# A change to a kernel

A Trainium2 kernel in raw Bass. Each change is traced through the code before it is run; then its result is given, and at the end why.

## The inputs

From the reference program:

~~~python
kernel_name = 'mk_sandwich_d1_jaxref_r8_cf1b76'
~~~

The reference program's inputs, by name, type and shape:

~~~text
L0_attn_x: float32 [16, 256, 256]
L0_attn_W_Q: float32 [16, 256, 128]
L0_attn_W_K: float32 [16, 256, 128]
L0_attn_W_V: float32 [16, 256, 128]
L0_attn_W_O: float32 [16, 128, 256]
L0_attn_b_Q: float32 [16, 128]
L0_attn_b_K: float32 [16, 128]
L0_attn_b_V: float32 [16, 128]
L0_attn_b_O: float32 [256]
L0_ffn_gate_W_packed: int32 [2048, 128]
L0_ffn_gate_scales: float32 [2048, 8]
L0_ffn_up_W_packed: int32 [2048, 128]
L0_ffn_up_scales: float32 [2048, 8]
L0_ffn_down_W_packed: int32 [256, 1024]
L0_ffn_down_scales: float32 [256, 64]
~~~

## The kernel

This version passes the check below. Parts that the changes do not touch are left out, as marked.

~~~python
import concourse.bass as bass
from concourse import mybir
from contextlib import ExitStack
F32 = mybir.dt.float32
F32R = mybir.dt.float32r
I32 = mybir.dt.int32
F16 = mybir.dt.float16
ALU = mybir.AluOpType
ACT = mybir.ActivationFunctionType
P = 128
D = 256
KT = D // P
HEADS = 16
E = 128
SEQ = 256
CHUNK = 512
TT = CHUNK // P
TOKENS = 16 * SEQ
NCH = TOKENS // CHUNK
HG = 4
EPS = 1e-5
MASKED = -100000.0 * float(E) ** 0.5
SCALE = float(E) ** -0.5
MLP = 2048
NT = MLP // P
BLK = 32
PIECES = 3 * NT
GELU_C = 0.7978845608028654
GELU_A = 0.044715
def both(a, b, h):
    return (a, h), (b, h if a == "q" else h + 1)
PAIRS = [both("q", "k", 0), both("q", "k", 1), both("v", "v", 0), both("v", "v", 2),
# ... lines 33 to 39 stand in the diff
def piece_of_step(n):
    c, j = n // HEADS, n % HEADS
    if c and j in W4_SLOTS:
# ... lines 43 to 54 stand in the diff
        self.sem, self.value = sem, value
    def add(self, ins, by=1):
        ins.then_inc(self.sem, by)
        self.value += by
        return self.value
def split_count(kind, h):
    return 1 + [(kind, h) in pair for pair in PAIRS].index(True)
STEPS_ALL = NCH * HEADS
def step_plan(n):
    last = STEPS_ALL - 1
    if n == last:
        return [("gu", 0), ("T", n), ("out", n - 3), ("z", n - 2), ("pT", n - 1), ("gu", 1)]
# ... lines 67 to 72 stand in the diff
    if n > 2:
        plan += [("out", n - 3)]
    if n % HEADS == HEADS - 2:
# ... lines 76 to 85 stand in the diff
        plan = step_plan(n)
        if n > 1 and ("scores", n + 1) in plan:
            plan.remove(("z", n - 2))
            plan.insert(plan.index(("scores", n + 1)) + 1, ("z", n - 2))
        yield from ((n, kind, m) for kind, m in plan)
FULLS = ("q", "k", "v", "z", "xT")
LAST_Z = ("z", STEPS_ALL - 1)
def whole(kind, m):
    return kind == "v" and m % 2 == 1
def full_key(n, kind, m):
    if kind == "xT":
        return (kind, n // HEADS + 1, m)
    if kind == "v":
        return (kind, n // HG, m)
    return (kind, m)
def full_places():
    place = {("xT", 0, 0): 0, ("xT", 0, 1): 1, ("q", 0): 2, ("k", 0): 3}
    gates, late, at = {}, [], len(place)
    for n, kind, m in STEPS:
        if kind == "gu" and m < 2:
            gates[m] = at
            at += 1
        elif kind in FULLS:
            key = full_key(n, kind, m)
            if kind == "z" and n == STEPS_ALL:
                at = place["z", m - 1] + FB
# ... lines 112 to 120 left out
def bank_of(key):
    return PLACE[key] % FB
def nth(key):
    return ORDER[PLACE[key]] + 1
def split(key):
    return SPLITS[PLACE[key]] + 1
def copied(key):
    return COPIES[PLACE[key]] + 1
class Memory:
    def __init__(self, nc, ctx):
        def sb(name, shape, dt=F32):
            return ctx.enter_context(nc.sbuf_tensor(name, shape, dt))
        self.ident = sb("ident", [P, P])
        self.power = sb("power", [P, TT])
# ... lines 135 to 141 left out
        self.w4_all = [big[:, s, :].rearrange("p (n r e) -> p n r e", r=2, e=P) for s in range(2)]
        self.wo_p = [sb(f"wo_{s}", [P, HEADS, D], F32R) for s in ("hi", "lo")]
        self.raw = sb("w_raw", [P, RAW, 2, D])
        self.bias_q = sb("bias_q", [P, HEADS])
        self.bias_k = sb("bias_k", [P, HEADS])
        self.bias_v = sb("bias_v", [P, HEADS])
        self.bias_o = sb("bias_o", [P, D])
        self.x_in = sb("x_in", [P, TT, D])
        self.x_res = sb("x_res", [P, TT, D])
        self.stream = sb("stream", [P, TT, D])
        self.xnT = [sb(f"xnT_{s}", [P, KT, CHUNK], F32R) for s in ("hi", "lo")]
        self.qT = [[sb(f"qT{i}_{s}", [P, 2, P], F32R) for s in ("hi", "lo")] for i in range(2)]
        self.kT = [[sb(f"kT{i}_{s}", [P, CHUNK], F32R) for s in ("hi", "lo")] for i in range(2)]
        self.q_early = [sb(f"q_early{i}", [P, 2, P]) for i in range(2)]
        self.k_early = [sb(f"k_early{i}", [P, 2, P]) for i in range(2)]
        self.v = [sb(f"v_{s}", [P, TT // 2, HG * E], F32R) for s in ("hi", "lo")]
# ... lines 158 to 160 left out
        self.pT = [sb(f"pT_{s}", [P, 2, 2, P], F32R) for s in ("hi", "lo")]
        self.turned = sb("turned", [P, 4, 3, 2, 32])
        self.back = [sb(f"back{i}", [P, 4, 3, 2, 32]) for i in range(2)]
        self.zT = [sb(f"zT_{s}", [P, CHUNK], F32R) for s in ("hi", "lo")]
        self.nmax = [[sb(f"nmax{i}{b}", [P, 2]) for b in range(2)] for i in range(2)]
        self.sums = [sb(f"sums{i}", [P, 4]) for i in range(2)]
        self.rsum = [sb(f"rsum{i}", [P, 4]) for i in range(2)]
# ... lines 168 to 172 left out
        self.stats = sb("stats", [P, TT, 6])
        self.mv = sb("mv", [P, TT, 2])
        self.var_eps = sb("var_eps", [P, TT])
        self.rstd = sb("rstd", [P, TT])
# ... lines 177 to 183 left out
        self.fbank = [bank(f"fbank{i}", [P, 512]) for i in range(FB)]
        self.ubank = [bank(f"ubank{i}", [P, 512]) for i in range(UB)]
        self.obank = [bank(f"obank{i}", [P, 2, D]) for i in range(2)]
        self.gbank = [*(self.fbank[GATES[i] % FB] for i in range(2)), self.fbank[bank_of(LAST_Z)]]
        self.hbank = [self.ubank[(2 * STEPS_ALL - UB + i) % UB] for i in range(3)]
    def parts_of(self, pair):
        (kind, h), _ = pair
# ... lines 191 to 195 left out
class Signals:
    def __init__(self, nc, ctx):
        def sem(name):
            return ctx.enter_context(nc.semaphore(name))
# ... lines 200 to 202 left out
        self.bias = sem("bias_loaded")
        self.const = sem("const_ready")
        self.words = sem("words_loaded")
        self.spread = sem("words_spread")
        self.w4 = sem("w4_dequantised")
        self.w4_hi = sem("w4_hi")
# ... lines 209 to 214 stand in the diff
        self.stored = sem("x1_stored")
        self.var = sem("variance_ready")
        self.rstd = sem("rstd_ready")
        self.xn = sem("xn_ready")
        self.full = sem("full_ready")
        self.hi = sem("full_hi")
        self.lo = sem("full_lo")
        self.late = sem("v_late_copied")
        self.scores = sem("scores_ready")
        self.masked = sem("masked_ready")
        self.exp = sem("exp_ready")
        self.rsum = sem("sums_inverted")
# ... lines 227 to 236 left out
        self.xT = sem("x1nT_ready")
# ... lines 238 to 240 left out
        self.up = sem("up_ready")
        self.sq = sem("square_ready")
        self.arg = sem("tanh_argument_ready")
        self.tanh = sem("tanh_ready")
        self.inter = sem("inter_ready")
        self.iT_hi = sem("inter_hi")
# ... lines 247 to 267 stand in the diff
        return [("down", j)] + ahead
    return ahead + [("down", j)]
MLP_STEPS = [(c, j, kind, m) for c in range(NCH) for j in range(NT) for kind, m in mlp_plan(c, j)]
def slot(n):
    c, m = n // NT, n % NT
    if c == 0 and m < 4:
# ... lines 274 to 305 stand in the diff
        sp.dma_start(mem.words[:], words_v[:, n * P:(n + 1) * P]).then_inc(s.words, 16)
        sp.dma_start(mem.scale[:], scales_v[:, n * P:(n + 1) * P].unsqueeze(1).broadcast_to(
            [P // 16, 16, P])).then_inc(s.words, 16)
    def w4_store(n):
# ... lines 310 to 329 stand in the diff
            bq, bk, bv, bo = biases
# ... lines 331 to 345 stand in the diff
        if done is not None:
# ... lines 347 to 369 stand in the diff
        if c < NCH - 1:
# ... lines 371 to 383 stand in the diff
        if bias is None:
            return act.activation(dst, bank, ACT.Copy)
        return act.activation(dst, bank, ACT.Identity, bias=bias)
    def queries(n, i, bank, bias):
        by_half = bank.rearrange("p (b r e) -> p b r e", r=2, e=P)
        full(n, mem.qT[i][0][:], by_half[:, :, 1, :], bias)
        act.activation(mem.q_early[i][:], by_half[:, :, 0, :], ACT.Identity,
                       bias=bias).then_inc(s.hi, 1)
    def keys(n, i, bank, bias):
        by_half = bank.rearrange("p (b r e) -> p b r e", r=2, e=P)
        full(n, mem.kT[i][0][:], bank, bias)
        act.activation(mem.k_early[i][:], by_half[:, :, 0, :], ACT.Identity,
                       bias=bias).then_inc(s.hi, 1)
    def exps(u, i, b):
        act.wait_ge(s.masked, u + 1)
        pr, nmax, sums = mem.probs[b], mem.nmax[i][b], mem.sums[i][:, 2 * b:2 * b + 2]
        act.activation(pr[:, 0:P], pr[:, 0:P], ACT.Exp, bias=nmax[:, 0:1],
                       scale=-1.0, accum_out=sums[:, 0:1])
        act.activation(pr[:, P:384], pr[:, P:384], ACT.Exp, bias=nmax[:, 1:2],
                       scale=-1.0, accum_out=sums[:, 1:2]).then_inc(s.exp, 1)
    def w4_hi(n):
        act.wait_ge(s.w4, n + 1)
        if n:
            act.wait_ge(s.w4_stored, n * 32)
        act.activation(mem.w4_hi[:], mem.w4[:], ACT.Copy).then_inc(s.w4_hi, 1)
# ... lines 409 to 414 left out
                       scale=GELU_C * GELU_A).then_inc(s.tanh, 1)
    def inter_hi(n, j):
        act.wait_ge(s.inter, n + 1)
        act.activation(mem.iT[j % 4][0], mem.act_v[j % 2], ACT.Copy).then_inc(s.iT_hi, 1)
    def weights_hi(n):
# ... lines 420 to 435 stand in the diff
            key = full_key(n, kind, m)
            count, bank = nth(key), mem.fbank[bank_of(key)][:]
            if kind == "q":
                queries(count, h % 2, bank, mem.bias_q[:, h:h + 1])
            elif kind == "k":
                keys(count, h % 2, bank, mem.bias_k[:, h:h + 1])
                for pair in pairs_of_step(n):
                    weights_hi(pair)
# ... lines 444 to 446 left out
            elif whole(kind, m):
                full(count, mem.v_late[:, m // 2, :], bank).then_inc(s.late, 1)
            elif kind == "v":
                full(count, mem.v[0][:, m // 2, :], bank).then_inc(s.hi, 1)
            elif kind == "z":
                full(count, mem.zT[0][:], bank, mem.bias_v[:, h:h + 1]).then_inc(s.hi, 1)
            else:
                full(count, mem.xnT[0][:, m, :], bank).then_inc(s.hi, 1)
        elif kind == "pT":
            act.wait_ge(s.back, 64 * (m + 1))
            act.activation(mem.pT[0][:].rearrange("p u b (a j) -> p (u b) a j", j=32),
                           mem.back[m % 2][:, :, 0:2].rearrange("p a u b j -> p (u b) a j"),
                           ACT.Copy).then_inc(s.pT_hi, 1)
        elif kind == "scores":
            for b in range(2):
                exps(2 * m + b, h % 2, b)
        elif kind == "gu":
            square(m, m)
            if m:
                inter_hi(m - 1, m - 1)
            tanh(m, m)
    act.wait_ge(s.w4_stored, PIECES * 32)
    act.wait_ge(s.words, PIECES * 32)
    for c, j, kind, m in MLP_STEPS:
        n = c * NT + m
        if kind == "xT":
            for kt in range(KT):
                act.wait_ge(s.xT, c * KT + kt + 1)
                act.activation(mem.xnT[0][:, kt, :], (mem.gbank, mem.hbank)[kt][0][:],
                               ACT.Copy).then_inc(s.xT_hi, 1)
        elif kind == "gu":
# ... lines 478 to 486 stand in the diff
                ins = act.activation(mem.stream[:, 2 * i:2 * i + 2, :], mem.obank[i][:], ACT.Copy)
            ins.then_inc(s.down_used, 1)
def tensor_program(nc, pe, mem, s):
    def three(out, a, b, start, stop, skip=False):
        nc.tensor.matmul(out, a[0], b[0], start=start, stop=False, skip_group_check=skip)
        nc.tensor.matmul(out, a[0], b[1], start=False, stop=False, skip_group_check=skip)
        return nc.tensor.matmul(out, a[1], b[0], start=False, stop=stop, skip_group_check=skip)
    def bank_free(place):
        before = place - FB
        if before in COPIES:
            pe.wait_ge(s.late, COPIES[before] + 1)
        elif before >= 0:
            pe.wait_ge(s.lo, SPLITS[before] + 1)
    def project(bank, h, which):
        for kt in range(KT):
            last = three(bank[:], [p[:, h, which, kt, :] for p in mem.wqk_p],
                         [p[:, kt, :] for p in mem.xnT], kt == 0, kt == KT - 1)
        last.then_inc(s.full, 1)
    def transpose_x(src, kt, bank):
        for t in range(TT):
            last = nc.tensor.transpose(bank[:, t * P:(t + 1) * P], src[:, t, kt:D:KT], mem.ident[:])
        return last
    def scores(u, i, b):
        bank, o = mem.ubank[u % UB], b * SEQ
        nc.tensor.matmul(bank[:, 0:P], mem.q_early[i][:, b, :], mem.k_early[i][:, b, :],
                         start=True, stop=True)
        three(bank[:, P:384], [p[:, b, :] for p in mem.qT[i]],
              [p[:, o:o + SEQ] for p in mem.kT[i]], True, True).then_inc(s.scores, 1)
# ... lines 515 to 540 stand in the diff
            key = full_key(n, kind, m)
            bank = mem.fbank[bank_of(key)]
            bank_free(PLACE[key])
        if kind in ("q", "k"):
            if kind == "q" and m < HEADS:
                pe.wait_ge(s.w_split, split_count("k", m))
            if kind == "q" and h == 0:
                pe.wait_ge(s.lo, split(("xT", m // HEADS, KT - 1)))
# ... lines 549 to 555 stand in the diff
            if m == 0 and c == 0:
                pe.wait_ge(s.w_split, split_count("v", first + HG - 1))
            for kt in range(KT):
                last = three(bank[:].rearrange("p (h e) -> p h e", h=HG),
                             [p[:, kt, m * P:(m + 1) * P] for p in mem.xnT],
                             [p[:, first:first + HG, kt, :] for p in mem.wv_p],
                             kt == 0, kt == KT - 1)
            last.then_inc(s.full, 1)
        elif kind == "scores":
            pe.wait_ge(s.lo, split(("k", m)))
            for b in range(2):
# ... lines 567 to 569 left out
                scores(u, h % 2, b)
        elif kind == "z":
            if m % HG == 0:
                pe.wait_ge(s.lo, split(("v", m // HG, TT - 2)))
                pe.wait_ge(s.late, copied(("v", m // HG, TT - 1)))
            e0 = (m % HG) * E
# ... lines 576 to 584 left out
            last.then_inc(s.full, 1)
        elif kind == "out":
            pe.wait_ge(s.lo, split(("z", m)))
            if h == 0 and m:
                pe.wait_ge(s.out_used, m // HEADS)
            if m < HEADS:
                pe.wait_ge(s.w_split, split_count("o", m))
            for t in range(TT):
                last = three(mem.obank[t // 2][:, t % 2, :],
                             [p[:, t * P:(t + 1) * P] for p in mem.zT],
                             [p[:, h, :] for p in mem.wo_p],
                             h == 0 and t % 2 == 0, h == HEADS - 1, skip=True)
            if h == HEADS - 1:
                last.then_inc(s.out, 1)
        elif kind == "gu":
            if m == 0:
                pe.wait_ge(s.lo, split(("xT", NCH, KT - 1)))
            if m < 2:
                bank_free(GATES[m])
                pe.wait_ge(s.masked, 2 * STEPS_ALL - 2 + m)
            else:
                pe.wait_ge(s.inter, before_in_slot(m) + 1)
            gate_up(m)
    for c, j, kind, m in MLP_STEPS:
# ... lines 609 to 615 stand in the diff
            ahead = c * NT + m
            if ahead == 4:
                pe.wait_ge(s.lo, split(LAST_Z))
                pe.wait_ge(s.masked, 2 * STEPS_ALL)
            elif m == NT:
                pe.wait_ge(s.xT_lo, c * KT + KT)
            else:
                pe.wait_ge(s.inter, before_in_slot(ahead) + 1)
            gate_up(ahead)
        else:
            pe.wait_ge(s.iT_hi, n + 1)
            pe.wait_ge(s.iT_lo, n + 1)
            if m == 0:
                pe.wait_ge(s.out_used, NCH)
                if c:
# ... lines 631 to 641 stand in the diff
    xn, x_in, x_res = mem.stream, mem.x_in, mem.x_res
    def after(ins):
        chain.add(ins)
        dve.wait_ge(s.dve, chain.value)
    def full(n, dst, hi, bank, bias=None):
        dve.wait_ge(s.hi, n)
        if bias is None:
            ins = dve.tensor_tensor(dst, bank, hi.bitcast(F32), ALU.subtract)
        else:
            ins = dve.scalar_tensor_tensor(dst, bank, bias, hi.bitcast(F32), ALU.add, ALU.subtract)
        ins.then_inc(s.lo, 1)
    def queries(n, i, bank, bias):
        full(n, mem.qT[i][1][:], mem.qT[i][0][:],
             bank.rearrange("p (b r e) -> p b r e", r=2, e=P)[:, :, 1, :], bias)
    def mask_scores(u, i, b):
        bank, pr, nmax = mem.ubank[u % UB], mem.probs[b], mem.nmax[i][b]
        dve.wait_ge(s.scores, u + 1)
        if u >= 2:
            dve.wait_ge(s.turned, u - 1)
        for lo, hi, part, mask in ((0, P, 0, mem.mask[:, P:SEQ]), (P, 384, 1, mem.mask[:])):
            last = dve.tensor_tensor_reduce(
                out=pr[:, lo:hi], in0=bank[:, lo:hi], in1=mask, scale=-SCALE, scalar=3.0e38,
# ... lines 664 to 671 stand in the diff
        after(last)
    def moments():
        for t in range(TT):
            last = dve.bn_aggr(mem.mv[:, t, :], mem.stats[:, t, :])
        last.then_inc(s.var, 1)
    def standardise(dst, src, t):
        for i in (t, t + 1):
            last = dve.tensor_scalar(dst[:, i, :], src[:, i, :], mem.mv[:, i, 0:1],
                                     mem.rstd[:, i:i + 1], ALU.subtract, ALU.mult)
        return last
    def finish_x1(part, c):
        if part in (0, 1):
            stats_of(xn, 2 * part)
        elif part == 2:
            moments()
        elif part in (3, 4):
            dve.wait_ge(s.rstd, x1_norm(c))
# ... lines 689 to 707 stand in the diff
    def spread(n):
        dve.wait_ge(s.words, n * 32 + 32)
        if n:
            dve.wait_ge(s.w4, n)
        after(dve.tensor_scalar(mem.spread[:], mem.words[:], 0xF0, 12, ALU.bitwise_and,
                                ALU.logical_shift_left))
        after(dve.scalar_tensor_tensor(mem.spread[:], mem.words[:], 0xF, mem.spread[:],
# ... lines 715 to 717 left out
        after(dve.tensor_scalar(mem.spread[:], mem.spread[:], 0x70007, 9, ALU.bitwise_and,
# ... lines 719 to 723 left out
    def extra(c, j, place):
        for part in X1_AT.get((j, place), ()) if c else ():
            finish_x1(part, c)
        for part in NEXT_AT.get((j, place), ()):
            norm_next_x(part, c)
        piece = piece_of_step(c * HEADS + j)
        if piece is not None and place == ("end" if j % HG == 1 else "sum"):
            spread(piece)
    def argument(n, j):
        dve.wait_ge(s.sq, n + 1)
        dve.scalar_tensor_tensor(mem.th[j % 2], mem.th[j % 2], 1.0 / GELU_A,
                                 mem.gbank[slot(n)][:], ALU.add, ALU.mult).then_inc(s.arg, 1)
    def gated(n, j):
        dve.wait_ge(s.tanh, n + 1)
        act_v = mem.act_v[j % 2]
        after(dve.scalar_tensor_tensor(act_v, mem.th[j % 2], 1.0, mem.gbank[slot(n)][:],
                                       ALU.add, ALU.mult))
# ... lines 741 to 765 stand in the diff
            key = full_key(n, kind, m)
            if whole(kind, m):
                if m == TT - 1:
                    extra(c, j, "end")
                continue
            count, bank = split(key), mem.fbank[bank_of(key)][:]
            if kind == "q":
                queries(count, h % 2, bank, mem.bias_q[:, h:h + 1])
            elif kind == "k":
                full(count, mem.kT[h % 2][1][:], mem.kT[h % 2][0][:], bank, mem.bias_k[:, h:h + 1])
            elif kind == "v":
                full(count, mem.v[1][:, m // 2, :], mem.v[0][:, m // 2, :], bank)
            elif kind == "z":
                full(count, mem.zT[1][:], mem.zT[0][:], bank, mem.bias_v[:, h:h + 1])
                if n < STEPS_ALL - 1:
                    invert_sums(n + 1, (n + 1) % 2)
                    extra(c, j, "sum")
            else:
                full(count, mem.xnT[1][:, m, :], mem.xnT[0][:, m, :], bank)
        elif kind == "T":
# ... lines 786 to 803 left out
        elif kind == "out" and m == STEPS_ALL - 4:
            dve.wait_ge(s.turned, 2 * STEPS_ALL)
            gated(0, 0)
        elif kind == "out" and h == HEADS - 1:
            dve.wait_ge(s.out, m // HEADS + 1)
            for i in range(2):
                last = dve.tensor_tensor(xn[:, 2 * i:2 * i + 2, :], mem.obank[i][:],
                                         mem.bias_o[:].unsqueeze(1).broadcast_to([P, 2, D]),
                                         ALU.add)
            last.then_inc(s.out_used, 1)
            dve.wait_ge(s.out_used, m // HEADS + 1)
    y = mem.stream
    def finish_y(part, c):
        if part in (0, 1):
            if c:
                dve.wait_ge(s.down_used, c)
            stats_of(y, 2 * part)
            if part == 1:
                moments()
        elif part in (2, 3):
            dve.wait_ge(s.rstd, y_norm(c))
            after(standardise(y, y, 2 * (part - 2)))
        else:
            t = 2 * (part - 4)
# ... lines 828 to 841 stand in the diff
        elif part in (2, 3):
            dve.wait_ge(s.rstd, y_next_norm(c))
            last = standardise(x_in, x_in, 2 * (part - 2))
            if part == 3:
                last.then_inc(s.xn, 1)
    def between(c, j):
        if j < 6:
            finish_y(j, c)
        elif 7 <= j < 11 and c < NCH - 1:
            norm_next_y(j - 7, c)
    for c, j, kind, m in MLP_STEPS:
        n = c * NT + m
        if kind == "xT":
            for kt in range(KT):
                dve.wait_ge(s.xT_hi, c * KT + kt + 1)
                dve.tensor_tensor(mem.xnT[1][:, kt, :], (mem.gbank, mem.hbank)[kt][0][:],
                                  mem.xnT[0][:, kt, :].bitcast(F32),
                                  ALU.subtract).then_inc(s.xT_lo, 1)
        elif kind == "gu":
            argument(n, m)
            if n >= 2:
                dve.wait_ge(s.iT_lo, n - 1)
            gated(n, m)
            if c == 0 and m < 9:
                for part in ((0, 1) if m == 4 else (m - 3,)):
# ... lines 867 to 874 stand in the diff
    pool.memset(mem.power[:], -0.5).then_inc(s.const, 1)
    pool.wait_ge(s.pool, 2)
    pool.affine_select(out=mem.ident[:], in_=mem.ident[:], compare_op=ALU.not_equal, fill=1.0,
                       base=0, pattern=[[-1, P]], channel_multiplier=1).then_inc(s.const, 1)
    pool.affine_select(out=mem.mask[:, P:SEQ], in_=mem.mask[:, P:SEQ], compare_op=ALU.is_ge,
                       fill=MASKED, base=0, pattern=[[-1, P]],
                       channel_multiplier=1).then_inc(s.const, 1)
    pool.wait_ge(s.const, 3)
    chain = Tally(s.pool, 2)
    def roots(count):
        pool.wait_ge(s.var, count)
# ... lines 886 to 891 stand in the diff
            pool.wait_ge(s.w4_stored, n * 32)
        pair = mem.spread[:].bitcast(F16).rearrange("p (w r) -> p r w", r=2)
        chain.add(pool.tensor_scalar(mem.scale[:], mem.scale[:], 16384.0, 1.0, ALU.mult, ALU.mult))
        pool.wait_ge(s.pool, chain.value)
        for r in range(2):
            last = pool.tensor_tensor(mem.w4[:, r, :], pair[:, r, :], mem.scale[:], ALU.mult)
        last.then_inc(s.w4, 1)
    def w4_lo(n):
        pool.wait_ge(s.w4_hi, n + 1)
# ... lines 901 to 908 stand in the diff
                last = pool.tensor_scalar(pr[:, lo:hi], pr[:, lo:hi], mem.rsum[i][:, at:at + 1],
                                          1.0, ALU.mult, ALU.mult)
            last.then_inc(s.probs, 1)
    def weights_lo(n):
        pool.wait_ge(s.w_hi, n + 1)
# ... lines 914 to 920 stand in the diff
        pool.wait_ge(s.iT_hi, n + 1)
        hi, lo = mem.iT[j % 4]
        pool.tensor_tensor(lo, mem.act_v[j % 2], hi.bitcast(F32),
                           ALU.subtract).then_inc(s.iT_lo, 1)
    for n, kind, m in STEPS:
        c, j = n // HEADS, n % HEADS
        if kind == "T":
# ... lines 928 to 930 left out
            piece = piece_of_step(n - 1) if n else None
            if piece is not None:
                scaled(piece)
                w4_lo(piece)
            if c and j == X1_ROOTS:
                roots(x1_norm(c))
            if j == NEXT_ROOTS:
                roots(next_norm(c))
        elif kind == "pT":
            pool.wait_ge(s.pT_hi, m + 1)
            hi, lo = mem.pT
            pool.tensor_tensor(lo[:].rearrange("p u b (a j) -> p (u b) a j", j=32),
                               mem.back[m % 2][:, :, 0:2].rearrange("p a u b j -> p (u b) a j"),
                               hi[:].bitcast(F32).rearrange("p u b (a j) -> p (u b) a j", j=32),
                               ALU.subtract).then_inc(s.pT_lo, 1)
        elif kind == "gu" and m:
            inter_lo(m - 1, m - 1)
    for c, j, kind, m in MLP_STEPS:
        if kind == "gu":
            inter_lo(c * NT + m - 1, m - 1)
            if j == (2 if c == 0 else 1):
                roots(y_norm(c))
# ... lines 953 to 959 stand in the diff
    x1 = nc.dram_tensor("x1_scratch", (TOKENS, D), F32, kind="Internal").ap()
    x1_v = x1.rearrange("(t p) d -> p t d", p=P)
    w4_v = [nc.dram_tensor(f"w4_{s}_scratch", (P, PIECES, 2, P), F32, kind="Internal").ap()
            for s in ("hi", "lo")]
    turned_v = nc.dram_tensor("turned_scratch", (2, 4, 32, 4, 192), F32, kind="Internal").ap()
    with ExitStack() as ctx:
        mem, s = Memory(nc, ctx), Signals(nc, ctx)
        block = ctx.enter_context(nc.Block())
        @block.sync
        def _(sp):
            load_program(sp, mem, s, x_v, w_pairs, (bq, bk, bv, bo), words, scales, w4_v, x1_v,
                         turned_v, out_v)
# ... lines 972 to 983 left out
def kernel(**inputs):
# ... lines 985 to 991 left out
    for kind in "qkv":
# ... lines 993 to 996 left out
    def columns(kind):
        gate, up = (given[f"ffn_{m}_{kind}"].reshape(q, P, 2, -1).transpose(3, 0, 2, 1)
# ... lines 999 to 1020 left out
~~~

## The check

Each version is built for the chip and then run in the instruction-level simulator with its race detector on. The run must end, and the outputs must be finite and agree with the reference within bounds. A version can fail by a data race, a semaphore race, a deadlock, NaN or inf, wrong values, a read of memory that it has not written, or a refusal by the build. The simulator fills memory that was never written with NaN and refuses most reads of bytes that still belong to an earlier tile.

## Change 1, to the kernel above

~~~diff
--- before.py
+++ after.py
@@ -33,7 +33,7 @@
          both("q", "k", 2), both("q", "k", 3)]
 for h in range(0, HEADS - HG, HG):
     PAIRS += [both("o", "o", h), both("q", "k", h + 4), both("q", "k", h + 5), both("o", "o", h + 2),
-              both("v", "v", h + 4), both("v", "v", h + 6), both("q", "k", h + 6),
+              both("q", "k", h + 6), both("v", "v", h + 4), both("v", "v", h + 6),
               both("q", "k", h + 7)]
 PAIRS += [both("o", "o", HEADS - HG), both("o", "o", HEADS - 2)]
 FIRST_PAIRS = 4
@@ -43,12 +43,15 @@
         piece = (c - 1) * len(W4_SLOTS) + W4_SLOTS.index(j)
         return piece if piece < PIECES else None
     return None
+def w4_place(unit):
+    q, r = unit // 3, unit % 3
+    return 4 * q + 2 * r if r < 2 else 2 * NT + 2 * q
 def pairs_of_step(n):
     first = FIRST_PAIRS + 2 * n
     return range(first, min(first + 2, len(PAIRS)))
 RAW = 2
 FB, UB = 3, 3
-W4_SLOTS = [1, 3, 5, 7, 9, 11, 13]
+W4_SLOTS = [1, 3, 5, 7, 9, 11, 13, 15]
 X1_ROOTS, NEXT_ROOTS = 6, 13
 class Tally:
     def __init__(self, sem, value=0):
@@ -67,6 +70,9 @@
     if n == last + 1:
         return [("out", n - 3), ("z", n - 2), ("pT", n - 1), ("gu", 2), ("out", n - 2),
                 ("z", n - 1), ("gu", 3), ("out", n - 1)]
+    values = [("v", t) for t in range(TT)]
+    if n == 0:
+        return [("q", 1), ("k", 1), ("scores", 0), *values, ("T", 0), ("scores", 1)]
     plan = [("q", n + 1), ("k", n + 1), ("T", n)]
     if n % HEADS == HEADS - 2:
         plan += [("xT", 0)]
@@ -76,10 +82,8 @@
         plan += [("xT", 1)]
     if n > 1:
         plan += [("z", n - 2)]
-    if n > 0:
-        plan += [("pT", n - 1)]
-    values = [("v", t) for t in range(TT)] if n % HG == 1 else []
-    return plan + (values + [("scores", n + 1)] if n == 1 else [("scores", n + 1)] + values)
+    plan += [("pT", n - 1), ("scores", n + 1)]
+    return plan + values if n > 1 and n % HG == 1 else plan
 STEPS = [(n, kind, m) for n in range(STEPS_ALL + 1) for kind, m in step_plan(n)]
 def vector_steps():
     for n in range(STEPS_ALL + 1):
@@ -209,6 +213,10 @@
         self.w4_lo = sem("w4_lo")
         self.w4_stored = sem("w4_stored")
         self.w4_all = [sem(f"w4_loaded{q}") for q in range(NT // 2)]
+        self.first_x = [sem(f"first_x_loaded{t}") for t in range(TT)]
+        self.first_xn = sem("first_xn_ready")
+        self.first_xT = sem("first_half_xT_ready")
+        self.first_hi = sem("first_half_xT_hi")
         self.x = sem("x_loaded")
         self.xres = sem("x_res_loaded")
         self.res_used = sem("residual_added")
@@ -247,21 +255,25 @@
         self.iT_lo = sem("inter_lo")
         self.down = sem("down_ready")
         self.down_used = sem("down_evacuated")
+        self.last_down = sem("last_down_ready")
+        self.last_y = sem("last_y_ready")
         self.y = sem("y_ready")
         self.yres = sem("y_res_loaded")
         self.y_stored = sem("y_stored")
 def x1_norm(c):
-    return 2 * c + 1
+    return 2 * c + 2
 def next_norm(c):
-    return 2 * c + 2
+    return 2 * c + 3
 def y_norm(c):
-    return 2 * NCH + 2 * c + (1 if c < NCH else 0)
+    return 2 * NCH + 2 * c + (2 if c < NCH else 1)
 def y_next_norm(c):
-    return 2 * NCH + 2 * c + 2
+    return 2 * NCH + 2 * c + 3
 def mlp_plan(c, j):
     ahead = [("gu", j + 2)] if c < NCH - 1 or j + 2 < NT else []
-    if c == 0 and j < 2:
-        ahead = []
+    if c == 0 and j < 3:
+        ahead = [("gu", 4)] if j == 0 else []
+    if c == NCH - 1 and j >= NT - 4:
+        ahead = [("gu", NT - 2), ("gu", NT - 1)] if j == NT - 4 else []
     if j == NT - 3:
         return ahead + ([("xT", 0)] if c < NCH - 1 else []) + [("down", j)]
     if j == NT - 2:
@@ -274,32 +286,49 @@
         return m % 2
     if c == 0:
         return (m - 2) % 3 if m < NT - 2 else m - NT + 3
+    if n == NCH * NT - 1:
+        return 0
     return 1 if m == NT - 1 else m % 3
 def before_in_slot(n):
     return next((i for i in range(n - 1, -1, -1) if slot(i) == slot(n)), None)
 def load_program(sp, mem, s, x_v, w_pairs, biases, words_v, scales_v, w4_v, x1_v, turned_v, out_v):
+    half = TT // 2
     def chunk(view, c):
         return view[:, c * TT:(c + 1) * TT, :]
-    def load_w4(q):
-        last = (6 * q + 5) // 2
-        sp.wait_ge(s.full, nth(("k", (NCH - 1) * HEADS + min(last, HEADS - 1))))
-        if last >= HEADS:
-            sp.wait_ge(s.full, nth(("v", STEPS_ALL // HG - 1, TT - 1)))
-        sp.wait_ge(s.w4_stored, 32 * (6 * q + 6))
+    def part_of(view, c, i):
+        return view[:, c * TT + i * half:c * TT + (i + 1) * half, :]
+    def load_w4(unit):
+        q, r = unit // 3, unit % 3
+        if r < 2:
+            sp.wait_ge(s.full, nth(("k", (NCH - 1) * HEADS + 2 * q + r)))
+        else:
+            sp.wait_ge(s.full, nth(("v", (NCH - 1) * (HEADS // HG) + (2 * q + 1) // HG, TT - 1)))
+        sp.wait_ge(s.w4_stored, 32 * PIECES)
+        at = w4_place(unit)
         for part in range(2):
-            sp.dma_start(mem.w4_all[part][:, 6 * q:6 * q + 6].bitcast(F32),
-                         w4_v[part][:, 6 * q:6 * q + 6]).then_inc(s.w4_all[q], 16)
+            sp.dma_start(mem.w4_all[part][:, at:at + 2].bitcast(F32),
+                         w4_v[part][:, 2 * unit:2 * unit + 2]).then_inc(s.w4_all[q], 16)
     def load_pair(n):
         if n >= RAW:
             sp.wait_ge(s.w_split, n - RAW + 1)
         sp.dma_start(mem.raw[:, n % RAW], w_pairs[n]).then_inc(s.w[n % RAW], 16)
-    def next_x(c, src):
-        sp.wait_ge(s.xn, c + 1)
-        sp.dma_start(mem.x_in[:], src).then_inc(s.x, 16)
-    def finish(c):
-        sp.wait_ge(s.res_used, c * 2)
-        sp.dma_start(chunk(x1_v, c - 1), mem.stream[:]).then_inc(s.stored, 16)
-        sp.dma_start(mem.x_res[:], chunk(x_v, c)).then_inc(s.xres, 16)
+    def next_x(c, i):
+        if c:
+            sp.wait_ge(s.xn, c)
+        else:
+            sp.wait_ge(s.first_xn, TT)
+        if c == NCH - 1:
+            sp.wait_ge(s.stored, 32 * (NCH - 2))
+        src = part_of(x_v, c + 1, i) if c < NCH - 1 else part_of(x1_v, 0, i)
+        sp.dma_start(mem.x_in[:, i * half:(i + 1) * half], src).then_inc(s.x, 16)
+    def store_x1(c, i):
+        sp.wait_ge(s.res_used, (c - 1) * 2 + i + 1)
+        sp.dma_start(part_of(x1_v, c - 1, i),
+                     mem.stream[:, i * half:(i + 1) * half]).then_inc(s.stored, 16)
+    def load_res(c, i):
+        if c:
+            sp.wait_ge(s.res_used, c * 2)
+        sp.dma_start(mem.x_res[:, i * half:(i + 1) * half], part_of(x_v, c, i)).then_inc(s.xres, 16)
     def w4_load(n):
         if n:
             sp.wait_ge(s.w4, n)
@@ -310,20 +339,23 @@
         sp.wait_ge(s.w4_lo, n + 1)
         for part, src in enumerate((mem.w4_hi[:].bitcast(F32), mem.w4[:])):
             sp.dma_start(w4_v[part][:, n:n + 1], src.unsqueeze(1)).then_inc(s.w4_stored, 16)
-    def send_around(n):
+    def send(n):
         i = n % 2
         sp.wait_ge(s.turned, 2 * n + 2)
         if n >= 2:
             sp.wait_ge(s.back, 64 * (n - 1))
         sp.dma_start(turned_v[i].rearrange("a i k c -> (a i) k c"),
                      mem.turned[:].rearrange("p k u b j -> p k (u b j)")).then_inc(s.sent, 16)
+    def fetch(n):
+        i = n % 2
         if n >= 2:
             sp.wait_ge(s.full, nth(("z", n - 2)))
         sp.wait_ge(s.sent, 16 * (n + 1))
         for k in range(4):
             sp.dma_start(mem.back[i][32 * k:32 * k + 32].rearrange("p a u b j -> p a (u b j)"),
                          turned_v[i][:, :, k].rearrange("a i c -> i a c")).then_inc(s.back, 16)
-    sp.dma_start(mem.x_in[:], chunk(x_v, 0)).then_inc(s.x, 16)
+    for t in range(TT):
+        sp.dma_start(mem.x_in[:, t:t + 1], x_v[:, t:t + 1, :]).then_inc(s.first_x[t], 16)
     for n in range(FIRST_PAIRS):
         load_pair(n)
         if n == 1:
@@ -331,15 +363,14 @@
             for dst, src in ((mem.bias_q, bq), (mem.bias_k, bk), (mem.bias_v, bv)):
                 sp.dma_start(dst[:], src[:, :]).then_inc(s.bias, 16)
             sp.dma_start(mem.bias_o[:], bo.partition_broadcast(P)).then_inc(s.bias, 16)
-    sp.dma_start(mem.x_res[:], chunk(x_v, 0)).then_inc(s.xres, 16)
     for n in pairs_of_step(0):
         load_pair(n)
-    next_x(0, chunk(x_v, 1))
     for n in range(STEPS_ALL):
         c, j = n // HEADS, n % HEADS
-        send_around(n)
+        send(n)
         for pair in pairs_of_step(n + 1):
             load_pair(pair)
+        fetch(n)
         if n == HEADS - 1:
             w4_load(0)
         done = piece_of_step(n - 1) if n else None
@@ -347,23 +378,26 @@
             w4_store(done)
             if done + 1 < PIECES:
                 w4_load(done + 1)
-        if c and j == 10:
-            finish(c)
-            if c == 1:
-                sp.wait_ge(s.stored, 16)
-        if j == 14 and 0 < c + 1 < NCH:
-            next_x(c + 1, chunk(x_v, c + 2) if c + 1 < NCH - 1 else chunk(x1_v, 0))
-        if c == NCH - 1:
-            for q in range(NT // 2):
-                if j == min((6 * q + 5) // 2, HEADS - 2) + 1:
-                    load_w4(q)
+        if j in (3, 5):
+            next_x(c, (j - 3) // 2)
+        elif c and j in (11, 13):
+            store_x1(c, (j - 11) // 2)
+        elif j == 15:
+            load_res(c, 0)
+            if c == NCH - 1:
+                load_res(c, 1)
+        elif c and j == 1:
+            load_res(c - 1, 1)
+        if c == NCH - 1 and j >= 2:
+            load_w4(j - 2)
+    for unit in range(HEADS - 2, PIECES // 2):
+        load_w4(unit)
     def finish_y(c):
         sp.wait_ge(s.y, c + 1)
         dst = chunk(out_v, c - 1) if c else chunk(x1_v, NCH - 1)
         sp.dma_start(dst, mem.stream[:]).then_inc(s.y_stored, 16)
-        if c < NCH:
-            sp.dma_start(mem.x_res[:], chunk(x1_v, c)).then_inc(s.yres, 16)
-    sp.wait_ge(s.stored, 16 * (NCH - 1))
+        sp.dma_start(mem.x_res[:], chunk(x1_v, c)).then_inc(s.yres, 16)
+    sp.wait_ge(s.stored, 32 * (NCH - 1))
     for c in range(NCH):
         if c == NCH - 2:
             sp.wait_ge(s.y_stored, 16)
@@ -371,13 +405,16 @@
             if c:
                 sp.wait_ge(s.xT, c * KT)
             else:
-                sp.wait_ge(s.xn, NCH + 1)
+                sp.wait_ge(s.xn, NCH)
             sp.dma_start(mem.x_in[:], chunk(x1_v, c + 1)).then_inc(s.x, 16)
         if c == NCH - 1:
             sp.wait_ge(s.y_stored, 16)
         finish_y(c)
-    finish_y(NCH)
-    sp.wait_ge(s.y_stored, 16 + NCH * 16)
+    for i in range(2):
+        sp.wait_ge(s.last_y, i + 1)
+        sp.dma_start(part_of(out_v, NCH - 1, i),
+                     mem.stream[:, i * half:(i + 1) * half]).then_inc(s.y_stored, 16)
+    sp.wait_ge(s.y_stored, 16 * NCH + 32)
 def scalar_program(act, mem, s):
     def full(n, dst, bank, bias=None):
         act.wait_ge(s.full, n)
@@ -420,16 +457,19 @@
         act.wait_ge(s.w[n % RAW], 16 * (n // RAW + 1))
         act.activation(mem.parts_of(PAIRS[n])[0], mem.raw[:, n % RAW], ACT.Copy).then_inc(s.w_hi, 1)
     weights_hi(0)
+    act.wait_ge(s.first_xT, 1)
+    for kt in range(KT):
+        act.activation(mem.xnT[0][:, kt, 0:SEQ], mem.ubank[kt][:, 0:SEQ],
+                       ACT.Copy).then_inc(s.first_hi, 1)
+    weights_hi(1)
     for kt in range(KT):
         key = ("xT", 0, kt)
-        full(nth(key), mem.xnT[0][:, kt, :], mem.fbank[bank_of(key)][:]).then_inc(s.hi, 1)
+        full(nth(key), mem.xnT[0][:, kt, SEQ:], mem.fbank[bank_of(key)][:, 0:SEQ]).then_inc(s.hi, 1)
     act.wait_ge(s.bias, 64)
-    for kind, part, bias in (("q", queries, mem.bias_q), ("k", keys, mem.bias_k)):
-        part(nth((kind, 0)), 0, mem.fbank[bank_of((kind, 0))][:], bias[:, 0:1])
-    for n in range(1, FIRST_PAIRS):
-        weights_hi(n)
-    for b in range(2):
-        exps(b, 0, b)
+    weights_hi(2)
+    queries(nth(("q", 0)), 0, mem.fbank[bank_of(("q", 0))][:], mem.bias_q[:, 0:1])
+    keys(nth(("k", 0)), 0, mem.fbank[bank_of(("k", 0))][:], mem.bias_k[:, 0:1])
+    weights_hi(3)
     for n, kind, m in STEPS:
         c, j, h = n // HEADS, n % HEADS, m % HEADS
         if kind in FULLS:
@@ -478,9 +518,9 @@
             square(n, m)
             inter_hi(n - 1, m - 1)
             tanh(n, m)
+        elif m == NT - 1 and c == NCH - 1:
+            inter_hi(n, m)
         elif m == NT - 1:
-            if c == NCH - 1:
-                inter_hi(n, m)
             act.wait_ge(s.y_stored, c * 16 + 16)
             act.wait_ge(s.down, c + 1)
             for i in range(2):
@@ -515,26 +555,30 @@
     def gate_up(n):
         i = n % NT
         if n < NT and i % 2 == 0:
-            pe.wait_ge(s.w4_all[i // 2], 32)
+            pe.wait_ge(s.w4_all[i // 2], 96)
         for up, banks in ((0, mem.gbank), (1, mem.hbank)):
             for kt in range(KT):
-                piece = 6 * (i // 2) + 2 * (i % 2) + up
+                piece = w4_place(3 * (i // 2) + i % 2) + up
                 last = three(banks[slot(n)][:], [p[:, piece, kt, :] for p in mem.w4_all],
                              [p[:, kt, :] for p in mem.xnT], kt == 0, kt == KT - 1)
             last.then_inc(s.up if up else s.gate, 1)
     pe.wait_ge(s.const, 3)
-    pe.wait_ge(s.xn, 1)
-    for kt in range(KT):
-        transpose_x(mem.stream, kt, mem.fbank[bank_of(("xT", 0, kt))]).then_inc(s.full, 1)
+    for t in range(TT):
+        pe.wait_ge(s.first_xn, t + 1)
+        for kt in range(KT):
+            bank = mem.ubank[kt] if t < 2 else mem.fbank[bank_of(("xT", 0, kt))]
+            last = nc.tensor.transpose(bank[:, t % 2 * P:(t % 2 + 1) * P],
+                                       mem.stream[:, t, kt:D:KT], mem.ident[:])
+            if t == TT - 1:
+                last.then_inc(s.full, 1)
+        if t == 1:
+            last.then_inc(s.first_xT, 1)
     pe.wait_ge(s.lo, KT)
     pe.wait_ge(s.w_split, split_count("k", 0))
     for m, kind in enumerate("qk"):
         key = (kind, 0)
         bank_free(PLACE[key])
         project(mem.fbank[bank_of(key)], 0, m)
-    pe.wait_ge(s.lo, KT + 2)
-    for b in range(2):
-        scores(b, 0, b)
     for n, kind, m in STEPS:
         c, j, h = n // HEADS, n % HEADS, m % HEADS
         if kind in FULLS:
@@ -549,7 +593,7 @@
             project(bank, h, 0 if kind == "q" else 1)
         elif kind == "xT":
             if m == 0:
-                pe.wait_ge(s.xn, c + 2)
+                pe.wait_ge(s.xn, c + 1)
             transpose_x(mem.stream, m, bank).then_inc(s.full, 1)
         elif kind == "v":
             first = j // HG * HG
@@ -609,7 +653,7 @@
         n = c * NT + m
         if kind == "xT":
             pe.wait_ge(s.inter, c * NT + NT - 3)
-            pe.wait_ge(s.xn, NCH + 2 + c)
+            pe.wait_ge(s.xn, NCH + 1 + c)
             for kt in range(KT):
                 transpose_x(mem.x_in, kt, (mem.gbank, mem.hbank)[kt][0]).then_inc(s.xT, 1)
         elif kind == "gu":
@@ -631,11 +675,13 @@
                     pe.wait_ge(s.down_used, c)
             for t in range(TT):
                 out = mem.obank[t // 2][:, t % 2, :].rearrange("p (h e) -> p h e", e=P)
-                k = 6 * (m // 2) + 4
+                k = w4_place(3 * (m // 2) + 2)
                 last = three(out, [p[:, t * P:(t + 1) * P] for p in mem.iT[m % 4]],
                              [p[:, k:k + 2, m % 2, :] for p in mem.w4_all],
                              m == 0 and t % 2 == 0, m == NT - 1, skip=True)
-            if m == NT - 1:
+                if c == NCH - 1 and m == NT - 1 and t % 2:
+                    last.then_inc(s.last_down, 1)
+            if c < NCH - 1 and m == NT - 1:
                 last.then_inc(s.down, 1)
 def vector_program(dve, mem, s):
     chain = Tally(s.dve)
@@ -664,8 +710,10 @@
                 op0=ALU.add, op1=ALU.min, accum_out=nmax[:, part:part + 1])
         last.then_inc(s.masked, 1)
     def invert_sums(n, i):
-        dve.wait_ge(s.exp, 2 * n + 2)
-        dve.reciprocal(mem.rsum[i][:], mem.sums[i][:]).then_inc(s.rsum, 1)
+        for b in range(2):
+            dve.wait_ge(s.exp, 2 * n + b + 1)
+            dve.reciprocal(mem.rsum[i][:, 2 * b:2 * b + 2],
+                           mem.sums[i][:, 2 * b:2 * b + 2]).then_inc(s.rsum, 1)
     def stats_of(src, t):
         for i in (t, t + 1):
             last = dve.bn_stats(mem.stats[:, i, :], src[:, i, :])
@@ -689,19 +737,19 @@
             after(standardise(xn, xn, 2 * (part - 3)))
         else:
             t = 2 * (part - 5)
-            dve.wait_ge(s.xres, c * 16)
+            dve.wait_ge(s.xres, c * 32)
             dve.tensor_tensor(xn[:, t:t + 2, :], xn[:, t:t + 2, :], x_res[:, t:t + 2, :],
                               ALU.add).then_inc(s.res_used, 1)
     def norm_next_x(part, c):
         if part in (0, 1):
-            dve.wait_ge(s.x, c * 16 + 32)
+            dve.wait_ge(s.x, c * 32 + 32)
             stats_of(x_in, 2 * part)
         elif part == 2:
             moments()
         else:
             dve.wait_ge(s.rstd, next_norm(c))
             if c:
-                dve.wait_ge(s.stored, c * 16)
+                dve.wait_ge(s.stored, c * 32)
             last = standardise(xn, x_in, 2 * (part - 3))
             if part == 4:
                 last.then_inc(s.xn, 1)
@@ -741,25 +789,33 @@
         dve.wait_ge(s.up, n + 1)
         dve.scalar_tensor_tensor(act_v, act_v, 0.5, mem.hbank[slot(n)][:],
                                  ALU.mult, ALU.mult).then_inc(s.inter, 1)
-    dve.wait_ge(s.x, 16)
-    for t in (0, 2):
-        stats_of(x_in, t)
-    moments()
-    dve.wait_ge(s.rstd, 1)
-    for t in (0, 2):
-        last = standardise(xn, x_in, t)
-    last.then_inc(s.xn, 1)
+    def half_moments(i):
+        for t in (2 * i, 2 * i + 1):
+            last = dve.bn_aggr(mem.mv[:, t, :], mem.stats[:, t, :])
+        last.then_inc(s.var, 1)
+    for i in range(2):
+        for t in (2 * i, 2 * i + 1):
+            dve.wait_ge(s.first_x[t], 16)
+            last = dve.bn_stats(mem.stats[:, t, :], x_in[:, t, :])
+        after(last)
+        half_moments(i)
+    for t in range(TT):
+        dve.wait_ge(s.rstd, t // 2 + 1)
+        dve.tensor_scalar(xn[:, t, :], x_in[:, t, :], mem.mv[:, t, 0:1], mem.rstd[:, t:t + 1],
+                          ALU.subtract, ALU.mult).then_inc(s.first_xn, 1)
+    for kt in range(KT):
+        dve.wait_ge(s.first_hi, kt + 1)
+        dve.tensor_tensor(mem.xnT[1][:, kt, 0:SEQ], mem.ubank[kt][:, 0:SEQ],
+                          mem.xnT[0][:, kt, 0:SEQ].bitcast(F32), ALU.subtract)
     for kt in range(KT):
         key = ("xT", 0, kt)
-        full(split(key), mem.xnT[1][:, kt, :], mem.xnT[0][:, kt, :], mem.fbank[bank_of(key)][:])
+        full(split(key), mem.xnT[1][:, kt, SEQ:], mem.xnT[0][:, kt, SEQ:],
+             mem.fbank[bank_of(key)][:, 0:SEQ])
     dve.wait_ge(s.bias, 64)
     queries(split(("q", 0)), 0, mem.fbank[bank_of(("q", 0))][:], mem.bias_q[:, 0:1])
     full(split(("k", 0)), mem.kT[0][1][:], mem.kT[0][0][:], mem.fbank[bank_of(("k", 0))][:],
          mem.bias_k[:, 0:1])
     dve.wait_ge(s.const, 3)
-    for b in range(2):
-        mask_scores(b, 0, b)
-    invert_sums(0, 0)
     for n, kind, m in vector_steps():
         c, j, h = n // HEADS, n % HEADS, m % HEADS
         if kind in FULLS:
@@ -828,14 +884,14 @@
             if c:
                 dve.wait_ge(s.yres, c * 16)
             else:
-                dve.wait_ge(s.xres, NCH * 16)
+                dve.wait_ge(s.xres, NCH * 32)
             last = dve.tensor_tensor(y[:, t:t + 2, :], y[:, t:t + 2, :], x_res[:, t:t + 2, :],
                                      ALU.add)
             if part == 5:
                 last.then_inc(s.y, 1)
     def norm_next_y(part, c):
         if part in (0, 1):
-            dve.wait_ge(s.x, (NCH + 2 + c) * 16)
+            dve.wait_ge(s.x, NCH * 32 + (c + 1) * 16)
             stats_of(x_in, 2 * part)
             if part == 1:
                 moments()
@@ -867,8 +923,23 @@
                     finish_y(part, c)
             else:
                 between(c, j)
-    for part in range(6):
-        finish_y(part, NCH)
+    for i in range(2):
+        dve.wait_ge(s.last_down, i + 1)
+        for t in (2 * i, 2 * i + 1):
+            last = dve.bn_stats(mem.stats[:, t, :], mem.obank[i][:, t % 2, :])
+        after(last)
+        half_moments(i)
+    dve.wait_ge(s.y_stored, NCH * 16)
+    dve.wait_ge(s.yres, NCH * 16)
+    for i in range(2):
+        dve.wait_ge(s.rstd, y_norm(NCH) + i)
+        for t in (2 * i, 2 * i + 1):
+            last = dve.tensor_scalar(y[:, t, :], mem.obank[i][:, t % 2, :], mem.mv[:, t, 0:1],
+                                     mem.rstd[:, t:t + 1], ALU.subtract, ALU.mult)
+        after(last)
+        t = 2 * i
+        dve.tensor_tensor(y[:, t:t + 2, :], y[:, t:t + 2, :], x_res[:, t:t + 2, :],
+                          ALU.add).then_inc(s.last_y, 1)
 def pool_program(pool, mem, s):
     pool.memset(mem.ident[:], 0.0).then_inc(s.pool, 1)
     pool.memset(mem.mask[:], 0.0).then_inc(s.pool, 1)
@@ -886,6 +957,14 @@
         chain.add(pool.tensor_scalar(mem.var_eps[:], mem.mv[:, :, 1], EPS, 1.0, ALU.add, ALU.mult))
         pool.wait_ge(s.pool, chain.value)
         pool.tensor_tensor(mem.rstd[:], mem.var_eps[:], mem.power[:], ALU.pow).then_inc(s.rstd, 1)
+    def half_roots(count, i):
+        pool.wait_ge(s.var, count)
+        tiles = slice(2 * i, 2 * i + 2)
+        chain.add(pool.tensor_scalar(mem.var_eps[:, tiles], mem.mv[:, tiles, 1], EPS, 1.0, ALU.add,
+                                     ALU.mult))
+        pool.wait_ge(s.pool, chain.value)
+        pool.tensor_tensor(mem.rstd[:, tiles], mem.var_eps[:, tiles], mem.power[:, tiles],
+                           ALU.pow).then_inc(s.rstd, 1)
     def scaled(n):
         pool.wait_ge(s.spread, n + 1)
         if n:
@@ -901,8 +980,8 @@
         pool.tensor_tensor(mem.w4[:], mem.w4[:], mem.w4_hi[:].bitcast(F32),
                            ALU.subtract).then_inc(s.w4_lo, 1)
     def normalise(n, i):
-        pool.wait_ge(s.rsum, n + 1)
         for b in range(2):
+            pool.wait_ge(s.rsum, 2 * n + b + 1)
             pr = mem.probs[b]
             for lo, hi, part in ((0, P, 0), (P, 384, 1)):
                 at = 2 * b + part
@@ -914,7 +993,8 @@
         hi, lo = mem.parts_of(PAIRS[n])
         pool.tensor_tensor(lo, mem.raw[:, n % RAW], hi.bitcast(F32),
                            ALU.subtract).then_inc(s.w_split, 1)
-    roots(1)
+    for i in range(2):
+        half_roots(i + 1, i)
     for n in range(FIRST_PAIRS):
         weights_lo(n)
     def inter_lo(n, j):
@@ -953,7 +1033,8 @@
             elif j == 8 and c < NCH - 1:
                 roots(y_next_norm(c))
     inter_lo(NCH * NT - 1, NT - 1)
-    roots(y_norm(NCH))
+    for i in range(2):
+        half_roots(y_norm(NCH) + i, i)
 def block_kernel(nc, x, w_pairs, bq, bk, bv, bo, words, scales, out):
     x_v = x.rearrange("b (t p) d -> p (b t) d", p=P)
     out_v = out.rearrange("b (t p) d -> p (b t) d", p=P)
~~~

### Trace

1. Hunks in order.
   - PAIRS: `q,k h+6` moves ahead of the two v pairs.
   - `w4_place` is new; W4_SLOTS gains 15.
   - step_plan: step 0 now holds `("scores", 0)` and the v values; pT and scores follow for n ≥ 1.
   - Signals: `first_x`, `first_xn`, `first_xT`, `first_hi`, `last_down`, `last_y`. Norm counts shift by one.
   - mlp_plan: gu 4 moves to c=0, j=0; gu 14 and 15 share j=12 of the last chunk. `slot(127)` becomes 0.
   - load_program: w4 loads per unit; x, x_res and x1 transfers in halves; send and fetch separated; output in halves.
   - Scalar, tensor and vector prologues: xT in two halves through `ubank[0..1]` and `fbank`; the last down is read straight from `obank`.
   - Pool: `half_roots` at start and end; `rsum` counted per half.

2. Weights order. `pairs_of_step(n)` gives pairs 4+2n and 5+2n. For h=0: o0=6, qk4=7, qk5=8, o2=9, qk6=10, v4=11, v6=12, qk7=13. Pair 10 belongs to step 3 and q6 is projected in step 5; pair 12 belongs to step 4 and v4..7 come in step 5. For h=8, v14 is pair 28 (step 12), needed in step 13. The v pairs of group 0 are pairs 2 and 3, in the prologue. Every consumer follows its pair.

3. Is the first half of xT ordered? PE writes ubank[0] and ubank[1] for t<2 and increments `first_xT` on the last transpose of t=1. ACT waits `first_xT` 1, then increments `first_hi` per kt; DVE waits kt+1 before reading that bank. ACT on ubank[1] beside DVE on ubank[0] is two banks. Scores u=0 rewrites ubank[0] only after `pe.wait_ge(s.lo, split(("k", m)))`, which follows the DVE reads on its queue. Closed.

4. Does `scores 0` get its inversion? The prologue's `invert_sums(0, 0)` is gone; the DVE "scores" branch lies in left-out lines 786 to 803, so nothing is claimed about it.

5. Counts of x and xn. `next_x` adds 32 per chunk; `norm_next_x` waits `c * 32 + 32`. Eight chunks give 256, and `norm_next_y` waits `NCH * 32 + (c + 1) * 16`. `xn` reaches 1 at c=0 and 8 at c=7; the MLP's x_in load waits NCH = 8, and PE waits `NCH + 1 + c`. Stores total 7·32 = 224, the value waited for. These agree.

6. Residual loads. `load_res(c-1, 1)` is issued at c, j=1, so `xres` reaches 32c for `finish_x1`; the total of 256 matches `NCH * 32`. The overwrite waits `res_used` 2c, after both adds. Agrees.

7. w4 places. Unit 3q+r with r<2 lands at 4q+2r = 2(2q+r); gate_up reads 2i+up, the same place. Down reads 32+2q from source pieces 6q+4 and 6q+5. Three units with two DMAs each give 96, the PE wait. Heads and v groups are waited for through their last projections. What `big` aliases is left out.

8. Norm counts. The start gives var and rstd 1 and 2; `next_norm(0)` is 3; c=7 gives x1 = 16 and next = 17. `y_norm(0)` is 16+0+2 = 18, `y_next_norm(0)` is 19, `y_norm(7)` is 32, and the final halves are 33 and 34. The numbering is consistent provided every root is computed once.

9. Is every root still issued? Pool's MLP loop is printed:
   `if kind == "gu":` / `inter_lo(c * NT + m - 1, m - 1)` / `if j == (2 if c == 0 else 1):` / `roots(y_norm(c))`.
   For c=0 this needs a "gu" entry with j equal to 2. The new plan says `if c == 0 and j < 3: ahead = [("gu", 4)] if j == 0 else []`. By hand: j=0 gives gu 4 and down 0; j=1 gives down 1; j=2 gives down 2 alone; j=3 gives gu 5 and down 3. No gu entry has c=0 and j=2. The old plan put gu 4 exactly there (`j < 2` empty, then j=2 → gu 4). The Pool condition is not altered by the diff, so `roots(y_norm(0))` is never emitted.

10. Who waits for it? On DVE, c=0 and m=4 runs `finish_y(0, 0)` and `finish_y(1, 0)`; part 1 runs `moments()`, taking var to 18. At gu 5 (j=3), part m−3 = 2 runs `dve.wait_ge(s.rstd, y_norm(c))`, that is rstd ≥ 18. Pool's last root was `next_norm(7)`, so rstd is 17.

11. Can another increment fill the gap? Pool's next root is `elif j == 8 and c < NCH - 1: roots(y_next_norm(c))`, reached at gu 10 and waiting var 19. Pool must first pass `inter_lo(6)` at gu 7, which waits `iT_hi` 7. ACT's `inter_hi(6)` waits `inter` 7, produced by DVE's `gated(6)`, queued behind the blocked wait. So Pool cannot reach j=8. Even there, var 19 comes from DVE's `norm_next_y`, also behind the wait. PE stalls too: down 6 needs `iT_hi` 7. No other line increments `s.rstd` before then. The cycle is closed.

12. Correction to check: might gu 4 at j=0 itself fall under the condition? j=0 is neither 2 nor, with c=0, compared with 1. It does not.

13. Remaining places. Is iT[0] overwritten before down 0, now that gate_up(4) precedes it? ACT calls `inter_hi(4)` inside gu 5, and `inter_hi(4)` waits `inter` 5, which alone does not cover down 0. The `square` before it lies in left-out lines, but reading gate 5 would place it after down 0..2. At the tail, gu 15 in slot 0 waits `inter` of n=124, and `last_down` increments after t=1 and t=3 free `obank` 0 and 1 separately. DVE reads of one bank beside PE writes of the other do not collide.

14. Weighing: the missing root is certain on every schedule, because it depends only on the unrolled plan. The prologue and attention changes close on the printed lines apart from the left-out scores branch. The forecast is that the run enters the MLP phase and stops there, with DVE waiting for rstd 18 for ever and the other engines behind it.

Verdict before the run: it deadlocks (chance of passing: 3 in 100).

### Result

The version deadlocked.

~~~text
DeadlockException: Deadlock detected!
simulate(): machine quiescent with 31 timeline(s) still parked — deadlock:
  core 0 I-12636: parked on SemWait { wait: SyncWait { sync_type: semaphore, id: 161, ant_name: Some("inter_hi"), wait_mode: sem_ge_imm, wait_value: Some(7), wait_reg: None }, receive_overhead_ns: 12 }
  core 0 I-1749: parked on SemWait { wait: SyncWait { sync_type: semaphore, id: 167, ant_name: Some("y_ready"), wait_mode: sem_ge_imm, wait_value: Some(1), wait_reg: None }, receive_overhead_ns: 0 }
  core 0 I-19993: parked on SemWait { wait: SyncWait { sync_type: semaphore, id: 132, ant_name: Some("rstd_ready"), wait_mode: sem_ge_imm, wait_value: Some(18), wait_reg: None }, receive_overhead_ns: 7 }
  core 0 I-22891: parked on SemWait { wait: SyncWait { sync_type: semaphore, id: 161, ant_name: Some("inter_hi"), wait_mode: sem_ge_imm, wait_value: Some(7), wait_reg: None }, receive_overhead_ns: 35 }
[cut]
~~~

## Trying a fix

Step 9 of the trace found it: Pool's test for j == 2 meets no "gu" entry, so `rstd_ready` stops at 17 below the awaited 18. Both `inter_hi` waits for 7 and `y_ready` for 1 follow; the message is cut after four entries. The test must follow gu 4 to j=0.

~~~diff
--- before.py
+++ after.py
@@ -1029,5 +1029,5 @@
         if kind == "gu":
             inter_lo(c * NT + m - 1, m - 1)
-            if j == (2 if c == 0 else 1):
+            if j == (0 if c == 0 else 1):
                 roots(y_norm(c))
             elif j == 8 and c < NCH - 1:
~~~

At c=0, j=0 the only gate entry is gu 4. Pool finishes `inter_lo(3)`, then waits for var 18, which DVE supplies after `gated(4)` without needing that root, so rstd reaches 18 before gu 5 needs it. Later counts 19 to 34 stay consistent. The risk is a race or wrong value in the MLP phase or new tail, which the stop hid; their printed waits and bank orders agree. Chance of passing: 88 in 100.

The patched version passed the check.

The run confirms that the restored root ends the stop and that the MLP phase and new tail pass; on a chip it was not run. The patch cures the fault: Pool again emits `roots(y_norm(0))` after `inter_lo(3)`, the same point in its gate order as before the change, so no overlap and no part of the change is given up. The other printed tests, j == 1 and j == 8, still meet a "gu" entry.

## Why change 1 failed

The deciding rule comes from the code: a semaphore wait needs its increment in the program, and Pool's increment is emitted only where the unrolled plan holds an entry that meets its test. Before the change the plan held gu 4 at j=2 in chunk 0, so the test met it. A chip would hang too, since its engines synchronise through the same semaphores; that was not run.

The trace in hindsight. The forecast was right. Step 9 decided it by listing the chunk 0 entries and finding no gu at j=2; steps 10 and 11 carried it to the blocked wait. The message confirms the wait for rstd 18 (the 17 issued is counted from the code), and the parked waits on `inter_hi` 7 match step 11. Steps 4, 7 and 13 rest in part on left-out lines: the scores branch, what `big` aliases, and the body of `square`. The patched version leaves those parts unchanged, so its pass under the same check speaks for them in the simulator only.

To carry over. When a change moves a step within a shared plan, list every engine's loop condition keyed to the old position and confirm that each still meets an entry, so that no increment another engine waits for drops out of the unrolled program.
